# A change to a kernel

A Trainium2 kernel in raw Bass for eight cores. Each change is traced through the code before it is run; then its result is given, and at the end why.

## The inputs

From the reference program:

~~~python
kernel_name = 'mk_seq_postln_d1_jaxref_1024_0453b4'
def setup_inputs(seed: int = 0):
    np.random.seed(seed)
    _w = jnp.asarray
    def _L0_attn_setup():
        import jax, jax.numpy as jnp
        import numpy as np
        D_MODEL = 1024
        N_HEADS = 16
        D_LATENT = 256
        HEAD_DIM = D_MODEL // N_HEADS
        def apply_rope(x):
            B, T, H, D = x.shape
            inv_freq = 1.0 / 10000.0 ** (jnp.arange(0, D, 2, dtype=jnp.float32) / D)
            t = jnp.arange(T, dtype=jnp.float32)
            freqs = t[:, None] * inv_freq[None, :]
            sin_f = jnp.sin(freqs)[None, :, None, :]
            cos_f = jnp.cos(freqs)[None, :, None, :]
            x1, x2 = jnp.split(x, 2, axis=-1)
            return jnp.concatenate([x1 * cos_f - x2 * sin_f, x1 * sin_f + x2 * cos_f], axis=-1)
        key = jax.random.key(seed)
        ks = jax.random.split(key, 10)
        B, T = (4, 4096)
        s = lambda fan_in: 1.0 / np.sqrt(fan_in)
        return {'x': jax.random.normal(ks[0], (B, T, D_MODEL), dtype=jnp.float32), 'Wq': jax.random.normal(ks[1], (D_MODEL, D_MODEL), dtype=jnp.float32) * s(D_MODEL), 'bq': jnp.zeros((D_MODEL,), jnp.float32), 'Wdown': jax.random.normal(ks[2], (D_MODEL, D_LATENT), dtype=jnp.float32) * s(D_MODEL), 'bdown': jnp.zeros((D_LATENT,), jnp.float32), 'Wup': jax.random.normal(ks[3], (D_LATENT, 2 * D_MODEL), dtype=jnp.float32) * s(D_LATENT), 'bup': jnp.zeros((2 * D_MODEL,), jnp.float32), 'Wout': jax.random.normal(ks[4], (D_MODEL, D_MODEL), dtype=jnp.float32) * s(D_MODEL), 'bout': jnp.zeros((D_MODEL,), jnp.float32)}
    _L0_attn_in = _L0_attn_setup()
    def _L0_ffn_setup():
        import jax, jax.numpy as jnp
        import numpy as np
        DIM = 1024
        HIDDEN = 3072
        SCALE = 1.0 / 127.0
        def _dequant(w_int, dtype):
            return w_int.astype(dtype) * jnp.asarray(SCALE, dtype)
        key = jax.random.key(seed)
        k_x, k_g, k_u, k_d = jax.random.split(key, 4)
        x = jax.random.normal(k_x, (4, 2048, DIM), dtype=jnp.float32)
        w_gate = jax.random.randint(k_g, (HIDDEN, DIM), -127, 128, dtype=jnp.int32)
        w_up = jax.random.randint(k_u, (HIDDEN, DIM), -127, 128, dtype=jnp.int32)
        w_down = jax.random.randint(k_d, (DIM, HIDDEN), -127, 128, dtype=jnp.int32)
        return {'x': x, 'w_gate': w_gate, 'w_up': w_up, 'w_down': w_down}
    _L0_ffn_in = _L0_ffn_setup()
    _d = {
        "L0_attn_x": _L0_attn_in["x"],
        "L0_attn_Wq": _L0_attn_in["Wq"],
        "L0_attn_bq": _L0_attn_in["bq"],
        "L0_attn_Wdown": _L0_attn_in["Wdown"],
        "L0_attn_bdown": _L0_attn_in["bdown"],
        "L0_attn_Wup": _L0_attn_in["Wup"],
        "L0_attn_bup": _L0_attn_in["bup"],
        "L0_attn_Wout": _L0_attn_in["Wout"],
        "L0_attn_bout": _L0_attn_in["bout"],
        "L0_ffn_w_gate": _L0_ffn_in["w_gate"],
        "L0_ffn_w_up": _L0_ffn_in["w_up"],
        "L0_ffn_w_down": _L0_ffn_in["w_down"],
    }
    _x0 = _d["L0_attn_x"]
    _d["L0_attn_x"] = jax.random.normal(jax.random.fold_in(jax.random.key(seed), 1), (4, 8192, 1024), dtype=_x0.dtype)
    del _x0
    return _d
~~~

## The kernel

This version passes the check below. Parts that the changes do not touch are left out, as marked.

~~~python
import contextlib
import itertools
import numpy as np
import ml_dtypes
import concourse.bass as bass
import concourse.mybir as mybir
from concourse.bass_utils import run_bass_kernel_spmd
F32 = mybir.dt.float32
BF16 = mybir.dt.bfloat16
I32 = mybir.dt.int32
AF = mybir.ActivationFunctionType
ALU = mybir.AluOpType
AX = mybir.AxisListType
NCORES = 8
D = 1024
NH = 16
HD = 64
DL = 256
FF = 3072
TPC = 4096
ST = 512
NST = TPC // ST
NCH = TPC // 128
NB = 4
NM = FF // 128
EPS = 1e-5
SCL_FF = 1.0 / (127.0 * 127.0)
FIRST = ["L0", "L1"] + [f"K{j}" for j in range(8)] + [f"Q{j}" for j in range(8)]
VALUES = [f"V{m}{n}" for m in range(4) for n in range(2)]
PART = {
    (0, 0): ["L0", "L1", "V00"], (0, 1): ["Q0", "V01"],
# ... lines 32 to 35 left out
PART0 = {
    (0, 0): VALUES, (0, 1): [],
    (1, 0): ["L0", "L1"], (1, 1): ["V00", "V01", "V10", "V11", "Q0", "Q1"],
    (2, 0): ["V20", "V21", "V30", "V31", "Q2"], (2, 1): ["K0", "K1", "K2", "Q3"],
    (3, 0): ["Q4", "K3", "Q5"], (3, 1): ["K4", "K5", "Q6", "K6", "Q7", "K7"],
}
LEAD = 5
def on_act(s, u):
    return {"L": 1, "V": 0, "Q": 2, "K": 0 if s and u in ("K5", "K7") else 2}[u[0]]
def on_dve(s, u):
    return {"L": 0, "V": 1, "Q": 0, "K": 2 - on_act(s, u)}[u[0]]
def build_units():
    units = [(0, u) for u in FIRST]
    span = {}
    for s in range(1, NST):
        for c in range(4):
            for part in range(2):
                a = len(units)
                units += [(0 if s == 1 and c == 0 else s, u) for u in (PART0 if s == 1 else PART)[c, part]]
                span[s - 1, c, part] = (a, len(units))
    act = list(itertools.accumulate(on_act(s, u) for s, u in units))
    dve = list(itertools.accumulate(on_dve(s, u) for s, u in units))
    return units, span, act, dve
def build_nc():
    nc = bass.Bass("TRN2", target_bir_lowering=False)
    xt_d = nc.dram_tensor("xt", [NST, 128, 8 * ST], F32, kind="ExternalInput")
    xr_d = nc.dram_tensor("xr", [TPC, D], F32, kind="ExternalInput")
    wq_d = nc.dram_tensor("wq", [128, 8192], F32, kind="ExternalInput")
    wd_d = nc.dram_tensor("wd", [128, 2048], F32, kind="ExternalInput")
    wupk_d = nc.dram_tensor("wupk", [128, 2048], F32, kind="ExternalInput")
    wupv_d = nc.dram_tensor("wupv", [128, 2048], F32, kind="ExternalInput")
    wout_d = nc.dram_tensor("wout", [128, 8192], F32, kind="ExternalInput")
    wgu_d = nc.dram_tensor("wgu", [NM, 128, 2048], I32, kind="ExternalInput")
    wdn_d = nc.dram_tensor("wdn", [128, NM * 1024], I32, kind="ExternalInput")
    bias_d = nc.dram_tensor("bias", [128, 37], F32, kind="ExternalInput")
    bv_d = nc.dram_tensor("bv", [128, 1024], F32, kind="ExternalInput")
    bo_d = nc.dram_tensor("bo", [128, 1024], F32, kind="ExternalInput")
    odd_d = nc.dram_tensor("odd", [128, 16], I32, kind="ExternalInput")
    y_d = nc.dram_tensor("y", [TPC, D], F32, kind="ExternalOutput")
    v_s = [nc.dram_tensor(f"v_s{i}", [128, 4096], BF16) for i in range(2)]
    x1_s = nc.dram_tensor("x1_s", [TPC, D], BF16)
    wgu_s = nc.dram_tensor("wgu_s", [NM, 128, 2048], BF16)
    units, span, act_upto, dve_upto = build_units()
    NU = len(units)
    place = {(s, u): n for n, (s, u) in enumerate(units)}
    done = [max(place[s, u] for u in FIRST) for s in range(NST)]
# ... lines 82 to 84 left out
    late = contextlib.ExitStack()
    early = contextlib.ExitStack()
    stage = contextlib.ExitStack()
    with ctx:
        def sb(name, shape, dt, where=ctx):
            return where.enter_context(nc.sbuf_tensor(name, shape, dt))
        def sem(name):
            return ctx.enter_context(nc.semaphore(name))
        bias = sb("bias_sb", [128, 37], F32)
        bq, bk, bl, parity = bias[:, 0:16], bias[:, 16:32], bias[:, 32:34], bias[:, 34:36]
# ... lines 95 to 98 left out
        rstd = [sb(f"rstd{i}", [128, 1], F32) for i in range(2)]
        ve = [sb(f"ve{i}", [128, 1], F32) for i in range(2)]
        nmr = [sb(f"nmr{i}", [128, 1], F32) for i in range(2)]
        wgu = [sb(f"wgu{i}", [128, 2048], BF16) for i in range(4)]
        x1t0 = sb("x1t0", [128, 8 * 1024], BF16)
        sil = [sb(f"sil{i}", [128, 512], BF16) for i in range(4)]
        th = [sb(f"th{i}", [128, 512], F32) for i in range(2)]
        qh0 = sb("qh0", [128, 4096], BF16, late)
        kh0 = sb("kh0", [128, 4096], BF16, late)
        xt_f = sb("xt_f", [128, 4096], F32, stage)
        wd_f = sb("wd_f", [128, 2048], F32, stage)
        wupk_f = sb("wupk_f", [128, 2048], F32, stage)
        wq_f = sb("wq_f", [128, 8192], F32, stage)
        stage.close()
        wout = sb("wout_sb", [128, 8192], BF16, late)
        vg = [sb(f"vg{i}", [128, 4096], BF16, late) for i in range(2)]
        xb = [sb(f"xb{i}", [128, 1024], F32, late) for i in range(4)]
        qh = [qh0, sb("qh1", [128, 4096], BF16, late)]
        kh = [kh0, sb("kh1", [128, 4096], BF16, late)]
# ... lines 118 to 124 left out
        pt = [sb(f"pt{i}", [128, 512], BF16, late) for i in range(2)]
        zb = [sb(f"zb{i}", [128, 2048], BF16, late) for i in range(2)]
        ot = [sb(f"ot{i}", [128, 1024], BF16, late) for i in range(2)]
        x1b = [sb(f"x1b{i}", [128, 1024], BF16, late) for i in range(2)]
        bo = sb("bo_sb", [128, 1024], F32, late)
        wq = sb("wq_sb", [128, 8192], BF16, early)
        wd = sb("wd_sb", [128, 2048], BF16, early)
        wupk = sb("wupk_sb", [128, 2048], BF16, early)
        wupv = sb("wupv_sb", [128, 2048], BF16, early)
        bv = sb("bv_sb", [128, 1024], F32, early)
        xt = [sb(f"xt{i}", [128, 8 * ST], BF16, early) for i in range(2)]
        lat = sb("lat", [128, 2 * ST], BF16, early)
        vst = sb("vst", [128, 4096], BF16, early)
# ... lines 138 to 147 left out
        sp_ = ctx.enter_context(nc.psum_tensor("sp", [128, 2048], F32))
        pj = [ctx.enter_context(nc.psum_tensor(f"pj{i}", [128, 512], F32)) for i in range(4)]
        c_ld, bv_ld, bo_ld = sem("c_ld"), sem("bv_ld"), sem("bo_ld")
        xt0_ld = [sem(f"xt0_ld{c}") for c in range(8)]
        wd_ld, wk_ld = [sem(f"wd_ld{i}") for i in range(2)], [sem(f"wk_ld{i}") for i in range(2)]
        wq_ld = [sem(f"wq_ld{j}") for j in range(8)]
        wv_ld, wo_ld = sem("wv_ld"), sem("wo_ld")
        xt_ld = [sem(f"xt_ld{i}") for i in range(2)]
        xr_ld = [sem(f"xr_ld{i}") for i in range(4)]
        v_st, v_ld = sem("v_st"), [sem(f"v_ld{i}") for i in range(2)]
# ... lines 158 to 161 left out
        x1t_ld = [sem(f"x1t_ld{i}") for i in range(2)]
        x1r_ld = [sem(f"x1r_ld{i}") for i in range(3)]
        y_st = [sem(f"y_st{i}") for i in range(3)]
        dve_cast = sem("dve_cast")
        pe_ring, pe_s, pe_av, pe_o = sem("pe_ring"), sem("pe_s"), sem("pe_av"), sem("pe_o")
        act_ring, dve_ring = sem("act_ring"), sem("dve_ring")
        act_pk, dve_pk, dve_max, dve_sub = sem("act_pk"), sem("dve_pk"), sem("dve_max"), sem("dve_sub")
        act_exp, dve_sum, dve_rec, dve_wz = sem("act_exp"), sem("dve_sum"), sem("dve_rec"), sem("dve_wz")
        pool_pr, dve_pt, dve_z, act_ot = sem("pool_pr"), sem("dve_pt"), sem("dve_z"), sem("act_ot")
        pool_zero, pool_xb = sem("pool_zero"), sem("pool_xb")
# ... lines 172 to 174 left out
        dve_h, pe_dn, dve_r2, act_y = sem("dve_h"), sem("pe_dn"), sem("dve_r2"), sem("act_y")
        spg = sp_[:, :].rearrange("p (n c t) -> p n c t", n=16, t=2)
        def sync_prog(sp):
            sp.dma_start(wd_f[:, 0:1024], wd_d[:, 0:1024]).then_inc(wd_ld[0], 16)
            for c in range(8):
                sp.dma_start(xt_f[:, c * ST:(c + 1) * ST], xt_d[0, :, c * ST:(c + 1) * ST]).then_inc(xt0_ld[c], 16)
            sp.dma_start(wd_f[:, 1024:2048], wd_d[:, 1024:2048]).then_inc(wd_ld[1], 16)
            for i in range(2):
                sp.dma_start(wupk_f[:, 1024 * i:1024 * (i + 1)],
                             wupk_d[:, 1024 * i:1024 * (i + 1)]).then_inc(wk_ld[i], 16)
            for j in range(8):
                sp.dma_start(wq_f[:, j * 1024:(j + 1) * 1024], wq_d[:, j * 1024:(j + 1) * 1024]).then_inc(wq_ld[j], 16)
            def rows(j):
                sp.dma_start(xb[j % 4][:, :], xr_d[128 * j:128 * (j + 1), :]).then_inc(xr_ld[j % 4], 16)
            def values_out(s):
                sp.wait_ge(dve_ring, dve_upto[vdone[s]])
                sp.dma_start(v_s[s % 2][:, :], vst[:, :]).then_inc(v_st, 16)
            def values_in(s):
                sp.wait_ge(v_st, 16 * (s + 1))
                if s >= 2:
                    sp.wait_ge(pe_av, 8 * (s - 1))
                sp.dma_start(vg[s % 2][:, :].rearrange("p (i e) -> p i e", i=16),
                             bass.AP(v_s[s % 2], 0, [[256, 128], [32768, 16], [1, 256]])).then_inc(v_ld[s % 2], 16)
            def gate_up(n):
                sp.dma_start(wgu[n % 4][:, :], wgu_s[n % NM, :, :]).then_inc(wgu_ld[n % 4], 16)
            sp.wait_ge(dve_cast, 20)
            for j in range(4):
                rows(j)
            values_out(0)
            values_in(0)
            for k in range(NCH + 3):
                s, c = divmod(k, 4)
                if c == 3 and s + 1 < NST:
# ... lines 208 to 213 left out
                        x1_st[(k - 3) % 2], 16)
                    if k + 1 < NCH:
                        rows(k + 1)
                if k == 13:
                    sp.wait_ge(x1_st[0], 16 * 4)
                    sp.wait_ge(x1_st[1], 16 * 4)
                    x1_block(sp, 0)
# ... lines 221 to 251 left out
        def x1_block(sp, b):
            if b >= 2:
                sp.wait_ge(pe_gu, 4 * NM * (b - 1))
            for q in range(2):
                t0 = 1024 * b + 512 * q
                sp.dma_start_transpose(
                    x1t[b % 2][:, :].rearrange("p (c t) -> p c t", c=8)[:, :, 512 * q:512 * q + 512],
                    x1_s[t0:t0 + 512, :]).then_inc(x1t_ld[b % 2], 16)
        def y_store(sp, n):
            sp.wait_ge(act_y, n + 1)
            sp.dma_start(y_d[128 * n:128 * (n + 1), :], yb[n % 3][:, :]).then_inc(y_st[n % 3], 16)
        def gpsimd_prog(gp):
            gp.memset(zb[0][:, :], 0.0).then_inc(pool_zero, 1)
            gp.memset(zb[1][:, :], 0.0).then_inc(pool_zero, 1)
            gp.wait_ge(dve_cast, 17)
            gp.dma_start(wupv[:, :], wupv_d[:, :]).then_inc(wv_ld, 16)
            gp.dma_start(bv[:, :], bv_d[:, :]).then_inc(bv_ld, 16)
            gp.dma_start(xt[1][:, :], xt_d[1, :, :]).then_inc(xt_ld[1], 16)
            gp.dma_start(bo[:, :], bo_d[:, :]).then_inc(bo_ld, 16)
            gp.dma_start(wout[:, :], wout_d[:, :]).then_inc(wo_ld, 16)
            gp.wait_ge(c_ld, 32)
            def norm(j):
                gp.wait_ge(dve_mv, j + 1)
                if j >= 2:
                    if j - 2 < NCH:
                        gp.wait_ge(act_x1, j - 1)
                    else:
                        gp.wait_ge(act_y, j - 1 - NCH)
                gp.tensor_scalar_add(ve[j % 2][:, :], mv[j % 2][:, 1:2], EPS).then_inc(pool_ve, 1)
                gp.wait_ge(pool_ve, j + 1)
                gp.tensor_tensor(rstd[j % 2][:, :], ve[j % 2][:, :], mhalf, ALU.pow).then_inc(pool_rs, 1)
                gp.wait_ge(pool_rs, j + 1)
                gp.tensor_scalar(nmr[j % 2][:, :], mv[j % 2][:, 0:1], -1.0, rstd[j % 2][:, :],
                                 ALU.mult, ALU.mult).then_inc(pool_nm, 1)
            for k in range(NCH + 3):
                s, c = divmod(k, 4)
                if k < NCH and c == 0 and s + 2 < NST:
                    gp.wait_ge(pe_ring, xdone[s] + 1)
                    gp.dma_start(xt[s % 2][:, :], xt_d[s + 2, :, :]).then_inc(xt_ld[s % 2], 16)
                if 2 <= k < 2 + NM:
                    gp.dma_start(wgu_s[k - 2, :, :], wgu_d[k - 2, :, :]).then_inc(wgu_cv, 16)
                if k >= 3:
                    norm(k - 3)
                if k < NCH:
                    gp.wait_ge(dve_wz, k + 1)
                    if k >= 2:
                        gp.wait_ge(dve_pt, k - 1)
                    gp.tensor_mul(
                        pr[k % 2][:, :].rearrange("p (n t g) -> p n t g", n=16, t=2),
                        ex[k % 2][:, :].rearrange("p (n g) -> p n g", n=16).unsqueeze(2).broadcast_to([128, 16, 2, 16]),
                        wz[k % 2][:, :].rearrange("p (n t) -> p n t", n=16).unsqueeze(3).broadcast_to([128, 16, 2, 16]),
                    ).then_inc(pool_pr, 1)
                    if k == 0:
                        gp.wait_ge(bo_ld, 16)
                    gp.wait_ge(xr_ld[k % 4], 16 * (k // 4 + 1))
                    gp.tensor_add(xb[k % 4][:, :], xb[k % 4][:, :], bo[:, :]).then_inc(pool_xb, 1)
            gp.wait_ge(pe_o, 2 * NCH)
            gp.wait_ge(act_x1, NCH)
            gp.wait_ge(x1_st[0], 16 * (NCH // 2))
            gp.wait_ge(x1_st[1], 16 * (NCH // 2))
            for i in range(12):
                gp.wait_ge(pe_gu, 4 * (LEAD + i))
                gp.dma_start(wdn[:, 2048 * i:2048 * (i + 1)], wdn_d[:, 2048 * i:2048 * (i + 1)]).then_inc(wdn_ld, 16)
            for j in range(NCH, 2 * NCH):
                norm(j)
        banks = [[sp_[:, 512 * i:512 * (i + 1)] for i in range(4)], [p[:, :] for p in pj]]
        def tensor_prog(pe):
            def unit(n):
                s, u = units[n]
                out = pj[n % 4]
                if n >= 4:
                    pe.wait_ge(act_ring, act_upto[n - 4])
                    if dve_upto[n - 4]:
                        pe.wait_ge(dve_ring, dve_upto[n - 4])
                if u == "L0" and s:
                    pe.wait_ge(xt_ld[s % 2], 16 * ((s + 1) // 2 if s % 2 else s // 2))
                if u[0] == "L":
                    m = int(u[1])
                    if s == 0 and m == 1:
                        pe.wait_ge(dve_cast, 10)
                    for c in range(8):
                        if s == 0 and m == 0:
                            pe.wait_ge(dve_cast, c + 2)
                        mm = pe.matmul(out[:, :], wd[:, m * 1024 + c * 128:m * 1024 + (c + 1) * 128],
                                       xt[s % 2][:, c * ST:(c + 1) * ST], start=(c == 0), stop=(c == 7))
                elif u[0] == "V":
                    m, half = int(u[1]), int(u[2])
                    pe.wait_ge(act_ring, act_upto[place[s, "L1"]])
                    if s == 0:
                        pe.wait_ge(wv_ld, 16)
                    for c in range(2):
                        mm = pe.matmul(out[:, :], lat[:, c * ST + m * 128:c * ST + (m + 1) * 128],
                                       wupv[:, c * 1024 + half * 512:c * 1024 + (half + 1) * 512],
                                       start=(c == 0), stop=(c == 1))
                else:
                    j, nc_ = int(u[1]), 8 if u[0] == "Q" else 2
                    w, src = (wq, xt[s % 2]) if u[0] == "Q" else (wupk, lat)
                    if s == 0:
                        pe.wait_ge(dve_cast, 13 + j if u[0] == "Q" else 11 + j // 4)
                    if u[0] == "K":
                        pe.wait_ge(act_ring, act_upto[place[s, "L1"]])
                    for par in range(2):
                        for c in range(nc_):
                            x4 = src[:, c * ST:(c + 1) * ST].rearrange("p (k z r) -> p z k r", k=4, z=2)
                            a = (j * nc_ + c) * 128 + 64 * par
                            for z in range(2):
                                mm = pe.matmul(out[64 * z:64 * z + 64, 256 * par:256 * (par + 1)], w[:, a:a + 64],
                                               x4[:, z], start=(c == 0), stop=(c == nc_ - 1))
                mm.then_inc(pe_ring, 1)
            def gate_up(n, i, bank):
                up, t = divmod(i, 2)
                for c in range(8):
                    mm = pe.matmul(bank[i], wgu[n % 4][:, up * 1024 + c * 128:up * 1024 + (c + 1) * 128],
                                   x1t[n // NM % 2][:, c * 1024 + 512 * t:c * 1024 + 512 * (t + 1)],
                                   start=(c == 0), stop=(c == 7))
                mm.then_inc(pe_gu, 1)
            def lead(m, i):
                if m == 0 and i == 0:
                    pe.wait_ge(x1t_ld[0], 32)
                    pe.wait_ge(act_ring, act_upto[-1])
                    pe.wait_ge(dve_ring, dve_upto[-1])
                if i == 0:
                    pe.wait_ge(wgu_ld[m % 4], 16 * (m // 4 + 1))
                if m:
                    pe.wait_ge(dve_ga if i < 2 else dve_h, 2 * (m - 1) + i % 2 + 1)
                gate_up(m, i, banks[1])
            for n in range(len(FIRST)):
                unit(n)
            for k in range(NCH + 2):
                s, c = divmod(k, 4)
                if k < NCH:
                    pe.wait_ge(act_ring, act_upto[done[s]])
                    if dve_upto[done[s]]:
                        pe.wait_ge(dve_ring, dve_upto[done[s]])
                    if k >= 1:
                        pe.wait_ge(act_pk, 4 * k)
                        pe.wait_ge(dve_pk, 4 * k)
# ... lines 389 to 392 left out
                    for g in range(8):
                        for hf in range(2):
                            a = (8 * c + g) * 128
                            mm = pe.matmul(sp_[:, (8 * hf + g) * 128:(8 * hf + g + 1) * 128],
                                           qh[s % 2][64 * hf:64 * hf + 64, a:a + 128],
                                           kh[s % 2][64 * hf:64 * hf + 64, a:a + 128], start=True, stop=True)
                    mm.then_inc(pe_s, 1)
                if (s, c, 0) in span:
                    for n in range(*span[s, c, 0]):
# ... lines 402 to 405 left out
                if 1 <= k <= NCH:
# ... lines 407 to 411 left out
                    pe.wait_ge(v_ld[sj % 2], 16 * (sj // 2 + 1))
                    pe.wait_ge(dve_z, 4 * (j + 1))
                    if j >= 1:
                        pe.wait_ge(act_ot, 2 * j)
                    z4 = zb[j % 2][:, :].rearrange("p (n q e) -> p n q e", n=16, q=4)
                    for hf in range(2):
                        for g in range(8):
                            i8 = 8 * hf + g
                            for par in range(2):
                                mm = pe.matmul(
                                    sp_[64 * par:64 * par + 64, 1024 + 512 * hf + 64 * g:1024 + 512 * hf + 64 * (g + 1)],
                                    vg[sj % 2][:, i8 * 256 + cj * 64:i8 * 256 + cj * 64 + 64],
                                    z4[:, i8, :, 16 * par:16 * par + 16], start=True, stop=True)
                        mm.then_inc(pe_av, 1)
                if k >= 2:
                    j = k - 2
                    if j == 0:
                        pe.wait_ge(wo_ld, 16)
                    if k < NCH:
                        pe.wait_ge(act_pk, 4 * (k + 1))
                        pe.wait_ge(dve_pk, 4 * (k + 1))
# ... lines 433 to 478 left out
        def head_of(buf, par, j):
            return buf[:, :].rearrange("p (m e) -> p m e", e=32)[:, :, 16 * par + 2 * j:16 * par + 2 * j + 2]
        def head_in(bank, par):
            return bank[:, 256 * par:256 * (par + 1)].rearrange("p (m e) -> p m e", e=2)
        def scalar_prog(act):
# ... lines 484 to 487 left out
            def unit(n):
                s, u = units[n]
                if u[0] == "V":
                    return
                act.wait_ge(pe_ring, n + 1)
                if u[0] == "L":
                    m = int(u[1])
                    if s and m == 0:
                        act.wait_ge(pe_ring, max(done[s - 1], vdone[s - 1]) + 1)
                    act.activation(lat[:, m * ST:(m + 1) * ST], pj[n % 4][:, :], AF.Identity,
                                   bias=bl[:, m:m + 1]).then_inc(act_ring, 1)
                    return
                j = int(u[1])
                if j == 0 and s >= 2:
                    act.wait_ge(pe_s, 4 * (s - 1))
                buf, b_ = (kh, bk) if u[0] == "K" else (qh, bq)
                for par in range(on_act(s, u)):
                    act.activation(head_of(buf[s % 2], par, j), head_in(pj[n % 4], par), AF.Identity,
                                   bias=b_[:, 8 * par + j:8 * par + j + 1]).then_inc(act_ring, 1)
            def tanh(m, t):
                act.wait_ge(pe_gu, 4 * m + t + 1)
                if m:
                    act.wait_ge(dve_h, 2 * (m - 1) + t + 1)
                act.activation(th[t][:, :], banks[1][t], AF.Tanh, scale=0.5 / 127.0).then_inc(act_th, 1)
            for n in range(len(FIRST)):
                unit(n)
            for k in range(NCH + 3):
                s, c = divmod(k, 4)
                part = [n for n in range(*span[s, c, 0])] if (s, c, 0) in span else []
                if k < NCH:
                    act.wait_ge(pe_s, k + 1)
                    if k >= 2:
                        act.wait_ge(dve_sub, k - 1)
                    for q in range(4):
                        act.activation(s1[k % 2][32 * q:32 * q + 32, :].rearrange("p (n g) -> p n g", n=16),
                                       spg[32 * q:32 * q + 32, :, 16 * q:16 * q + 16, 0],
                                       AF.Copy).then_inc(act_pk, 1)
                    first = [n for n in part if units[n][1][0] != "V"][:1]
                    for n in first:
# ... lines 527 to 531 left out
                    for n in part:
                        if n not in first:
                            unit(n)
                if k - (NCH - 4) in range(LEAD):
                    for t in range(2):
                        tanh(k - (NCH - 4), t)
                if 1 <= k <= NCH:
# ... lines 539 to 541 left out
                    for hf in range(2):
                        act.wait_ge(pe_av, 2 * j + hf + 1)
                        act.activation(
                            ot[j % 2][:, :].rearrange("p (j z m e) -> p z m j e", j=8, z=2, e=2)[:, hf],
                            sp_[:, 1024 + 512 * hf:1024 + 512 * (hf + 1)].rearrange("p (m j e) -> p m j e", j=8, e=2),
                            AF.Copy).then_inc(act_ot, 1)
                if k >= 3:
                    j = k - 3
# ... lines 550 to 572 left out
                    act.activation(yb[n % 3][:, :], yb[n % 3][:, :], AF.Identity, bias=nmr[j % 2][:, :],
                                   scale=rstd[j % 2][:, :]).then_inc(act_y, 1)
        def vector_prog(v):
            pieces = ([(wd_ld[0], wd, wd_f, 0, 1024)]
                      + [(xt0_ld[c], xt[0], xt_f, c * ST, (c + 1) * ST) for c in range(8)]
                      + [(wd_ld[1], wd, wd_f, 1024, 2048)]
                      + [(wk_ld[i], wupk, wupk_f, 1024 * i, 1024 * (i + 1)) for i in range(2)]
                      + [(wq_ld[j], wq, wq_f, 1024 * j, 1024 * (j + 1)) for j in range(8)])
            for landed, dst, src, a, b in pieces:
                v.wait_ge(landed, 16)
                v.tensor_copy(dst[:, a:b], src[:, a:b]).then_inc(dve_cast, 1)
            v.wait_ge(c_ld, 32)
            v.wait_ge(bv_ld, 16)
            def unit(n):
                s, u = units[n]
                if not on_dve(s, u):
                    return
                if u[0] == "V":
                    m, half = int(u[1]), int(u[2])
                    if s and m == 0 and half == 0:
                        v.wait_ge(v_st, 16 * s)
                    v.wait_ge(pe_ring, n + 1)
                    v.tensor_add(
                        vst[:, :].rearrange("p (g m d) -> p g m d", g=16, m=4)[:, 8 * half:8 * half + 8, m, :],
                        pj[n % 4][:, :].rearrange("p (g d) -> p g d", g=8),
                        bv[:, 512 * half:512 * (half + 1)].rearrange("p (g d) -> p g d", g=8)).then_inc(dve_ring, 1)
                    return
                j = int(u[1])
                if s >= 2:
                    v.wait_ge(pe_s, 4 * (s - 1))
                v.wait_ge(pe_ring, n + 1)
                for par in range(2):
                    v.tensor_scalar(head_of(kh[s % 2], par, j), head_in(pj[n % 4], par),
                                    bk[:, 8 * par + j:8 * par + j + 1], None, ALU.add).then_inc(dve_ring, 1)
            def norm(j, src):
                for i in range(2):
                    v.wait_ge(dve_res if j < NCH else dve_r2, 2 * (j % NCH) + i + 1)
                    if j >= 2:
                        v.wait_ge(dve_mv, j - 1)
                    v.bn_stats(st6[j % 2][:, 6 * i:6 * i + 6], src[:, 512 * i:512 * (i + 1)]).then_inc(dve_bn, 1)
                v.wait_ge(dve_bn, 2 * j + 2)
                if j >= 2:
                    v.wait_ge(pool_nm, j - 1)
                v.bn_aggr(mv[j % 2][:, :], st6[j % 2][:, :]).then_inc(dve_mv, 1)
            def lead(m, t):
                v.wait_ge(act_th, 2 * m + t + 1)
                v.scalar_tensor_tensor(th[t][:, :], th[t][:, :], 1.0, banks[1][t], ALU.add, ALU.mult).then_inc(dve_ga, 1)
                v.wait_ge(dve_ga, 2 * m + t + 1)
                v.wait_ge(pe_gu, 4 * m + 2 + t + 1)
                if m == 0:
                    v.wait_ge(pe_s, NCH - 4)
                v.scalar_tensor_tensor(h[:, m * 1024 + 512 * t:m * 1024 + 512 * (t + 1)], th[t][:, :], 0.5 / 127.0,
                                       banks[1][2 + t], ALU.mult, ALU.mult).then_inc(dve_h, 1)
            v.wait_ge(pool_zero, 2)
            for k in range(NCH + 3):
                s, c = divmod(k, 4)
                i = k % 2
                if k < NCH:
# ... lines 631 to 638 left out
                    v.tensor_reduce(mx[i][:, :], s3, AX.X, ALU.max).then_inc(dve_max, 1)
                    v.wait_ge(dve_max, k + 1)
                    v.tensor_sub(s3, s3, mx[i][:, :].unsqueeze(2).broadcast_to([128, 16, 16])).then_inc(dve_sub, 1)
                    if (s, c, 0) in span:
                        for n in range(*span[s, c, 0]):
                            unit(n)
                if k >= 3:
                    norm(k - 3, xb[(k - 3) % 4])
                if k < NCH:
                    v.wait_ge(act_exp, k + 1)
                    v.tensor_reduce(sm[i][:, :], e3, AX.X, ALU.add).then_inc(dve_sum, 1)
                    v.wait_ge(dve_sum, k + 1)
                    v.reciprocal(rz[i][:, :], sm[i][:, :]).then_inc(dve_rec, 1)
# ... lines 652 to 654 left out
                    v.tensor_mul(wz[i][:, :].rearrange("p (n t) -> p n t", n=16),
                                 rz[i][:, :].unsqueeze(2).broadcast_to([128, 16, 2]),
                                 parity.unsqueeze(1).broadcast_to([128, 16, 2])).then_inc(dve_wz, 1)
                if k - (NCH - 4) in range(LEAD):
                    for t in range(2):
                        lead(k - (NCH - 4), t)
                if k < NCH:
                    v.wait_ge(pool_pr, k + 1)
                    if k >= 2:
                        v.wait_ge(dve_z, 4 * (k - 1))
                    v.transpose(pt[i][:, :], pr[i][:, :]).then_inc(dve_pt, 1)
                if 2 <= k < NCH + 2:
                    j = k - 2
                    v.wait_ge(pool_xb, j + 1)
                    for n in range(2):
                        v.wait_ge(pe_o, 2 * j + n + 1)
                        v.tensor_add(xb[j % 4][:, 512 * n:512 * (n + 1)], sp_[:, 512 * n:512 * (n + 1)],
                                     xb[j % 4][:, 512 * n:512 * (n + 1)]).then_inc(dve_res, 1)
                if k < NCH:
                    v.wait_ge(dve_pt, k + 1)
                    if k >= 2:
                        v.wait_ge(pe_av, 2 * (k - 1))
                    for q in range(4):
                        v.tensor_copy(
                            zb[i][32 * q:32 * q + 32, :].rearrange("p (n e) -> p n e", n=16)[:, :, 32 * q:32 * q + 32],
                            pt[i][32 * q:32 * q + 32, :].rearrange("p (n e) -> p n e", n=16)).then_inc(dve_z, 1)
                    if (s, c, 1) in span:
                        for n in range(*span[s, c, 1]):
                            unit(n)
# ... lines 684 to 717 left out
def _lhsT_pieces(W):
    K, M = W.shape
    kc, mt = K // 128, M // 128
    return np.ascontiguousarray(
        W.reshape(kc, 128, mt, 128).transpose(1, 2, 0, 3).reshape(128, mt * kc * 128))
def _rhs_pieces(W):
    K, N = W.shape
    return np.ascontiguousarray(W.reshape(K // 128, 128, N).transpose(1, 0, 2).reshape(128, K // 128 * N))
def kernel(L0_attn_x, L0_attn_Wq, L0_attn_bq, L0_attn_Wdown, L0_attn_bdown,
# ... lines 727 to 736 left out
    bo = np.asarray(L0_attn_bout, dtype=np.float32)
# ... lines 738 to 745 left out
    bk = np.ascontiguousarray(bu3[:, :HD]).reshape(D)
    bv = np.ascontiguousarray(bu3[order, HD:]).reshape(D)
    bias = np.zeros((128, 37), dtype=np.float32)
    for half in range(2):
# ... lines 750 to 760 left out
    common = dict(
        wq=_lhsT_pieces(Wq), wd=_lhsT_pieces(Wd), wupk=_lhsT_pieces(wk), wupv=_rhs_pieces(wv),
        wout=_rhs_pieces(Wo), wgu=wgu, wdn=_rhs_pieces(np.ascontiguousarray(wdn.T)),
        bias=bias, bv=np.ascontiguousarray(np.tile(bv[None, :], (128, 1))),
        bo=np.ascontiguousarray(np.tile(bo[None, :], (128, 1))), odd=odd,
# ... lines 766 to 781 left out
~~~

## The check

Each version is built for the chip and then run in the instruction-level simulator with its race detector on. The run must end, and the outputs must be finite and agree with the reference within bounds. A version can fail by a data race, a semaphore race, a deadlock, NaN or inf, wrong values, a read of memory that it has not written, or a refusal by the build. The simulator fills memory that was never written with NaN and refuses most reads of bytes that still belong to an earlier tile.

## Change 1, to the kernel above

~~~diff
--- before.py
+++ after.py
@@ -25,7 +25,7 @@
 NM = FF // 128
 EPS = 1e-5
 SCL_FF = 1.0 / (127.0 * 127.0)
-FIRST = ["L0", "L1"] + [f"K{j}" for j in range(8)] + [f"Q{j}" for j in range(8)]
+FIRST = [f"Q{j}" for j in range(8)] + ["L0", "L1"] + [f"K{j}" for j in range(8)]
 VALUES = [f"V{m}{n}" for m in range(4) for n in range(2)]
 PART = {
     (0, 0): ["L0", "L1", "V00"], (0, 1): ["Q0", "V01"],
@@ -36,14 +36,12 @@
 PART0 = {
     (0, 0): VALUES, (0, 1): [],
     (1, 0): ["L0", "L1"], (1, 1): ["V00", "V01", "V10", "V11", "Q0", "Q1"],
-    (2, 0): ["V20", "V21", "V30", "V31", "Q2"], (2, 1): ["K0", "K1", "K2", "Q3"],
+    (2, 0): ["Q2", "V20", "V21", "V30", "V31"], (2, 1): ["K0", "K1", "K2", "Q3"],
     (3, 0): ["Q4", "K3", "Q5"], (3, 1): ["K4", "K5", "Q6", "K6", "Q7", "K7"],
 }
 LEAD = 5
-def on_act(s, u):
-    return {"L": 1, "V": 0, "Q": 2, "K": 0 if s and u in ("K5", "K7") else 2}[u[0]]
-def on_dve(s, u):
-    return {"L": 0, "V": 1, "Q": 0, "K": 2 - on_act(s, u)}[u[0]]
+def on_act(u):
+    return {"L": 1, "V": 0, "Q": 2, "K": 2}[u[0]]
 def build_units():
     units = [(0, u) for u in FIRST]
     span = {}
@@ -53,8 +51,8 @@
                 a = len(units)
                 units += [(0 if s == 1 and c == 0 else s, u) for u in (PART0 if s == 1 else PART)[c, part]]
                 span[s - 1, c, part] = (a, len(units))
-    act = list(itertools.accumulate(on_act(s, u) for s, u in units))
-    dve = list(itertools.accumulate(on_dve(s, u) for s, u in units))
+    act = list(itertools.accumulate(on_act(u) for _, u in units))
+    dve = list(itertools.accumulate(u[0] == "V" for _, u in units))
     return units, span, act, dve
 def build_nc():
     nc = bass.Bass("TRN2", target_bir_lowering=False)
@@ -85,6 +83,7 @@
     late = contextlib.ExitStack()
     early = contextlib.ExitStack()
     stage = contextlib.ExitStack()
+    stage0 = contextlib.ExitStack()
     with ctx:
         def sb(name, shape, dt, where=ctx):
             return where.enter_context(nc.sbuf_tensor(name, shape, dt))
@@ -99,6 +98,8 @@
         rstd = [sb(f"rstd{i}", [128, 1], F32) for i in range(2)]
         ve = [sb(f"ve{i}", [128, 1], F32) for i in range(2)]
         nmr = [sb(f"nmr{i}", [128, 1], F32) for i in range(2)]
+        wupv_f = sb("wupv_f", [128, 2048], F32, stage0)
+        stage0.close()
         wgu = [sb(f"wgu{i}", [128, 2048], BF16) for i in range(4)]
         x1t0 = sb("x1t0", [128, 8 * 1024], BF16)
         sil = [sb(f"sil{i}", [128, 512], BF16) for i in range(4)]
@@ -148,10 +149,12 @@
         sp_ = ctx.enter_context(nc.psum_tensor("sp", [128, 2048], F32))
         pj = [ctx.enter_context(nc.psum_tensor(f"pj{i}", [128, 512], F32)) for i in range(4)]
         c_ld, bv_ld, bo_ld = sem("c_ld"), sem("bv_ld"), sem("bo_ld")
-        xt0_ld = [sem(f"xt0_ld{c}") for c in range(8)]
+        xt0_ld = [sem(f"xt0_ld{c}") for c in range(4)]
+        xt1_ld = [sem(f"xt1_ld{i}") for i in range(2)]
         wd_ld, wk_ld = [sem(f"wd_ld{i}") for i in range(2)], [sem(f"wk_ld{i}") for i in range(2)]
         wq_ld = [sem(f"wq_ld{j}") for j in range(8)]
-        wv_ld, wo_ld = sem("wv_ld"), sem("wo_ld")
+        wv_ld = [sem(f"wv_ld{i}") for i in range(2)]
+        wo_ld = [sem(f"wo_ld{j}") for j in range(8)]
         xt_ld = [sem(f"xt_ld{i}") for i in range(2)]
         xr_ld = [sem(f"xr_ld{i}") for i in range(4)]
         v_st, v_ld = sem("v_st"), [sem(f"v_ld{i}") for i in range(2)]
@@ -162,7 +165,7 @@
         x1t_ld = [sem(f"x1t_ld{i}") for i in range(2)]
         x1r_ld = [sem(f"x1r_ld{i}") for i in range(3)]
         y_st = [sem(f"y_st{i}") for i in range(3)]
-        dve_cast = sem("dve_cast")
+        dve_cast, pool_cast, act_cast = sem("dve_cast"), sem("pool_cast"), sem("act_cast")
         pe_ring, pe_s, pe_av, pe_o = sem("pe_ring"), sem("pe_s"), sem("pe_av"), sem("pe_o")
         act_ring, dve_ring = sem("act_ring"), sem("dve_ring")
         act_pk, dve_pk, dve_max, dve_sub = sem("act_pk"), sem("dve_pk"), sem("dve_max"), sem("dve_sub")
@@ -175,15 +178,20 @@
         dve_h, pe_dn, dve_r2, act_y = sem("dve_h"), sem("pe_dn"), sem("dve_r2"), sem("act_y")
         spg = sp_[:, :].rearrange("p (n c t) -> p n c t", n=16, t=2)
         def sync_prog(sp):
-            sp.dma_start(wd_f[:, 0:1024], wd_d[:, 0:1024]).then_inc(wd_ld[0], 16)
-            for c in range(8):
-                sp.dma_start(xt_f[:, c * ST:(c + 1) * ST], xt_d[0, :, c * ST:(c + 1) * ST]).then_inc(xt0_ld[c], 16)
-            sp.dma_start(wd_f[:, 1024:2048], wd_d[:, 1024:2048]).then_inc(wd_ld[1], 16)
-            for i in range(2):
-                sp.dma_start(wupk_f[:, 1024 * i:1024 * (i + 1)],
-                             wupk_d[:, 1024 * i:1024 * (i + 1)]).then_inc(wk_ld[i], 16)
+            for c in range(4):
+                sp.dma_start(xt_f[:, c * 1024:(c + 1) * 1024], xt_d[0, :, c * 1024:(c + 1) * 1024]).then_inc(xt0_ld[c], 16)
             for j in range(8):
                 sp.dma_start(wq_f[:, j * 1024:(j + 1) * 1024], wq_d[:, j * 1024:(j + 1) * 1024]).then_inc(wq_ld[j], 16)
+            for landed, dst, src in ((wd_ld, wd_f, wd_d), (wk_ld, wupk_f, wupk_d), (wv_ld, wupv_f, wupv_d)):
+                for i in range(2):
+                    sp.dma_start(dst[:, 1024 * i:1024 * (i + 1)], src[:, 1024 * i:1024 * (i + 1)]).then_inc(landed[i], 16)
+            sp.dma_start(bv[:, :], bv_d[:, :]).then_inc(bv_ld, 16)
+            sp.wait_ge(dve_cast, 16)
+            for i, dst in enumerate((wd_f, wupk_f)):
+                sp.dma_start(dst[:, :], xt_d[1, :, 2048 * i:2048 * (i + 1)]).then_inc(xt1_ld[i], 16)
+            for j in range(8):
+                sp.dma_start(wq_f[:, j * 1024:(j + 1) * 1024], wout_d[:, j * 1024:(j + 1) * 1024]).then_inc(wo_ld[j], 16)
+            sp.dma_start(bo[:, :], bo_d[:, :]).then_inc(bo_ld, 16)
             def rows(j):
                 sp.dma_start(xb[j % 4][:, :], xr_d[128 * j:128 * (j + 1), :]).then_inc(xr_ld[j % 4], 16)
             def values_out(s):
@@ -197,11 +205,12 @@
                              bass.AP(v_s[s % 2], 0, [[256, 128], [32768, 16], [1, 256]])).then_inc(v_ld[s % 2], 16)
             def gate_up(n):
                 sp.dma_start(wgu[n % 4][:, :], wgu_s[n % NM, :, :]).then_inc(wgu_ld[n % 4], 16)
-            sp.wait_ge(dve_cast, 20)
+            values_out(0)
+            sp.wait_ge(pool_cast, 4)
+            values_in(0)
             for j in range(4):
+                sp.wait_ge(act_cast, j + 1)
                 rows(j)
-            values_out(0)
-            values_in(0)
             for k in range(NCH + 3):
                 s, c = divmod(k, 4)
                 if c == 3 and s + 1 < NST:
@@ -214,7 +223,7 @@
                         x1_st[(k - 3) % 2], 16)
                     if k + 1 < NCH:
                         rows(k + 1)
-                if k == 13:
+                if k == NCH - 8:
                     sp.wait_ge(x1_st[0], 16 * 4)
                     sp.wait_ge(x1_st[1], 16 * 4)
                     x1_block(sp, 0)
@@ -263,12 +272,11 @@
         def gpsimd_prog(gp):
             gp.memset(zb[0][:, :], 0.0).then_inc(pool_zero, 1)
             gp.memset(zb[1][:, :], 0.0).then_inc(pool_zero, 1)
-            gp.wait_ge(dve_cast, 17)
-            gp.dma_start(wupv[:, :], wupv_d[:, :]).then_inc(wv_ld, 16)
-            gp.dma_start(bv[:, :], bv_d[:, :]).then_inc(bv_ld, 16)
-            gp.dma_start(xt[1][:, :], xt_d[1, :, :]).then_inc(xt_ld[1], 16)
-            gp.dma_start(bo[:, :], bo_d[:, :]).then_inc(bo_ld, 16)
-            gp.dma_start(wout[:, :], wout_d[:, :]).then_inc(wo_ld, 16)
+            for i, src in enumerate((wd_f, wupk_f)):
+                gp.wait_ge(xt1_ld[i], 16)
+                for c in range(2):
+                    a = 2048 * i + 1024 * c
+                    gp.tensor_copy(xt[1][:, a:a + 1024], src[:, 1024 * c:1024 * (c + 1)]).then_inc(pool_cast, 1)
             gp.wait_ge(c_ld, 32)
             def norm(j):
                 gp.wait_ge(dve_mv, j + 1)
@@ -290,8 +298,6 @@
                     gp.dma_start(xt[s % 2][:, :], xt_d[s + 2, :, :]).then_inc(xt_ld[s % 2], 16)
                 if 2 <= k < 2 + NM:
                     gp.dma_start(wgu_s[k - 2, :, :], wgu_d[k - 2, :, :]).then_inc(wgu_cv, 16)
-                if k >= 3:
-                    norm(k - 3)
                 if k < NCH:
                     gp.wait_ge(dve_wz, k + 1)
                     if k >= 2:
@@ -301,10 +307,14 @@
                         ex[k % 2][:, :].rearrange("p (n g) -> p n g", n=16).unsqueeze(2).broadcast_to([128, 16, 2, 16]),
                         wz[k % 2][:, :].rearrange("p (n t) -> p n t", n=16).unsqueeze(3).broadcast_to([128, 16, 2, 16]),
                     ).then_inc(pool_pr, 1)
-                    if k == 0:
+                if k >= 3:
+                    norm(k - 3)
+                if 1 <= k <= NCH:
+                    j = k - 1
+                    if j == 0:
                         gp.wait_ge(bo_ld, 16)
-                    gp.wait_ge(xr_ld[k % 4], 16 * (k // 4 + 1))
-                    gp.tensor_add(xb[k % 4][:, :], xb[k % 4][:, :], bo[:, :]).then_inc(pool_xb, 1)
+                    gp.wait_ge(xr_ld[j % 4], 16 * (j // 4 + 1))
+                    gp.tensor_add(xb[j % 4][:, :], xb[j % 4][:, :], bo[:, :]).then_inc(pool_xb, 1)
             gp.wait_ge(pe_o, 2 * NCH)
             gp.wait_ge(act_x1, NCH)
             gp.wait_ge(x1_st[0], 16 * (NCH // 2))
@@ -323,22 +333,22 @@
                     pe.wait_ge(act_ring, act_upto[n - 4])
                     if dve_upto[n - 4]:
                         pe.wait_ge(dve_ring, dve_upto[n - 4])
-                if u == "L0" and s:
-                    pe.wait_ge(xt_ld[s % 2], 16 * ((s + 1) // 2 if s % 2 else s // 2))
+                if u == "L0" and s == 1:
+                    pe.wait_ge(pool_cast, 4)
+                elif u == "L0" and s:
+                    pe.wait_ge(xt_ld[s % 2], 16 * (s // 2))
                 if u[0] == "L":
                     m = int(u[1])
-                    if s == 0 and m == 1:
-                        pe.wait_ge(dve_cast, 10)
+                    if s == 0:
+                        pe.wait_ge(dve_cast, 13 + m)
                     for c in range(8):
-                        if s == 0 and m == 0:
-                            pe.wait_ge(dve_cast, c + 2)
                         mm = pe.matmul(out[:, :], wd[:, m * 1024 + c * 128:m * 1024 + (c + 1) * 128],
                                        xt[s % 2][:, c * ST:(c + 1) * ST], start=(c == 0), stop=(c == 7))
                 elif u[0] == "V":
                     m, half = int(u[1]), int(u[2])
                     pe.wait_ge(act_ring, act_upto[place[s, "L1"]])
                     if s == 0:
-                        pe.wait_ge(wv_ld, 16)
+                        pe.wait_ge(dve_cast, 18)
                     for c in range(2):
                         mm = pe.matmul(out[:, :], lat[:, c * ST + m * 128:c * ST + (m + 1) * 128],
                                        wupv[:, c * 1024 + half * 512:c * 1024 + (half + 1) * 512],
@@ -347,7 +357,7 @@
                     j, nc_ = int(u[1]), 8 if u[0] == "Q" else 2
                     w, src = (wq, xt[s % 2]) if u[0] == "Q" else (wupk, lat)
                     if s == 0:
-                        pe.wait_ge(dve_cast, 13 + j if u[0] == "Q" else 11 + j // 4)
+                        pe.wait_ge(dve_cast, 5 + j if u[0] == "Q" else 15 + j // 4)
                     if u[0] == "K":
                         pe.wait_ge(act_ring, act_upto[place[s, "L1"]])
                     for par in range(2):
@@ -381,8 +391,6 @@
                 s, c = divmod(k, 4)
                 if k < NCH:
                     pe.wait_ge(act_ring, act_upto[done[s]])
-                    if dve_upto[done[s]]:
-                        pe.wait_ge(dve_ring, dve_upto[done[s]])
                     if k >= 1:
                         pe.wait_ge(act_pk, 4 * k)
                         pe.wait_ge(dve_pk, 4 * k)
@@ -426,7 +434,7 @@
                 if k >= 2:
                     j = k - 2
                     if j == 0:
-                        pe.wait_ge(wo_ld, 16)
+                        pe.wait_ge(act_cast, 8)
                     if k < NCH:
                         pe.wait_ge(act_pk, 4 * (k + 1))
                         pe.wait_ge(dve_pk, 4 * (k + 1))
@@ -501,7 +509,9 @@
                 if j == 0 and s >= 2:
                     act.wait_ge(pe_s, 4 * (s - 1))
                 buf, b_ = (kh, bk) if u[0] == "K" else (qh, bq)
-                for par in range(on_act(s, u)):
+                if u == "Q0" and s == 1:
+                    act.wait_ge(act_cast, 8)
+                for par in range(2):
                     act.activation(head_of(buf[s % 2], par, j), head_in(pj[n % 4], par), AF.Identity,
                                    bias=b_[:, 8 * par + j:8 * par + j + 1]).then_inc(act_ring, 1)
             def tanh(m, t):
@@ -532,6 +542,11 @@
                     for n in part:
                         if n not in first:
                             unit(n)
+                    if k == 0:
+                        for j in range(8):
+                            act.wait_ge(wo_ld[j], 16)
+                            act.activation(wout[:, j * 1024:(j + 1) * 1024], wq_f[:, j * 1024:(j + 1) * 1024],
+                                           AF.Copy).then_inc(act_cast, 1)
                 if k - (NCH - 4) in range(LEAD):
                     for t in range(2):
                         tanh(k - (NCH - 4), t)
@@ -573,11 +588,11 @@
                     act.activation(yb[n % 3][:, :], yb[n % 3][:, :], AF.Identity, bias=nmr[j % 2][:, :],
                                    scale=rstd[j % 2][:, :]).then_inc(act_y, 1)
         def vector_prog(v):
-            pieces = ([(wd_ld[0], wd, wd_f, 0, 1024)]
-                      + [(xt0_ld[c], xt[0], xt_f, c * ST, (c + 1) * ST) for c in range(8)]
-                      + [(wd_ld[1], wd, wd_f, 1024, 2048)]
+            pieces = ([(xt0_ld[c], xt[0], xt_f, c * 1024, (c + 1) * 1024) for c in range(4)]
+                      + [(wq_ld[j], wq, wq_f, 1024 * j, 1024 * (j + 1)) for j in range(8)]
+                      + [(wd_ld[i], wd, wd_f, 1024 * i, 1024 * (i + 1)) for i in range(2)]
                       + [(wk_ld[i], wupk, wupk_f, 1024 * i, 1024 * (i + 1)) for i in range(2)]
-                      + [(wq_ld[j], wq, wq_f, 1024 * j, 1024 * (j + 1)) for j in range(8)])
+                      + [(wv_ld[i], wupv, wupv_f, 1024 * i, 1024 * (i + 1)) for i in range(2)])
             for landed, dst, src, a, b in pieces:
                 v.wait_ge(landed, 16)
                 v.tensor_copy(dst[:, a:b], src[:, a:b]).then_inc(dve_cast, 1)
@@ -585,25 +600,16 @@
             v.wait_ge(bv_ld, 16)
             def unit(n):
                 s, u = units[n]
-                if not on_dve(s, u):
+                if u[0] != "V":
                     return
-                if u[0] == "V":
-                    m, half = int(u[1]), int(u[2])
-                    if s and m == 0 and half == 0:
-                        v.wait_ge(v_st, 16 * s)
-                    v.wait_ge(pe_ring, n + 1)
-                    v.tensor_add(
-                        vst[:, :].rearrange("p (g m d) -> p g m d", g=16, m=4)[:, 8 * half:8 * half + 8, m, :],
-                        pj[n % 4][:, :].rearrange("p (g d) -> p g d", g=8),
-                        bv[:, 512 * half:512 * (half + 1)].rearrange("p (g d) -> p g d", g=8)).then_inc(dve_ring, 1)
-                    return
-                j = int(u[1])
-                if s >= 2:
-                    v.wait_ge(pe_s, 4 * (s - 1))
+                m, half = int(u[1]), int(u[2])
+                if s and m == 0 and half == 0:
+                    v.wait_ge(v_st, 16 * s)
                 v.wait_ge(pe_ring, n + 1)
-                for par in range(2):
-                    v.tensor_scalar(head_of(kh[s % 2], par, j), head_in(pj[n % 4], par),
-                                    bk[:, 8 * par + j:8 * par + j + 1], None, ALU.add).then_inc(dve_ring, 1)
+                v.tensor_add(
+                    vst[:, :].rearrange("p (g m d) -> p g m d", g=16, m=4)[:, 8 * half:8 * half + 8, m, :],
+                    pj[n % 4][:, :].rearrange("p (g d) -> p g d", g=8),
+                    bv[:, 512 * half:512 * (half + 1)].rearrange("p (g d) -> p g d", g=8)).then_inc(dve_ring, 1)
             def norm(j, src):
                 for i in range(2):
                     v.wait_ge(dve_res if j < NCH else dve_r2, 2 * (j % NCH) + i + 1)
@@ -639,9 +645,6 @@
                     v.tensor_reduce(mx[i][:, :], s3, AX.X, ALU.max).then_inc(dve_max, 1)
                     v.wait_ge(dve_max, k + 1)
                     v.tensor_sub(s3, s3, mx[i][:, :].unsqueeze(2).broadcast_to([128, 16, 16])).then_inc(dve_sub, 1)
-                    if (s, c, 0) in span:
-                        for n in range(*span[s, c, 0]):
-                            unit(n)
                 if k >= 3:
                     norm(k - 3, xb[(k - 3) % 4])
                 if k < NCH:
@@ -655,6 +658,9 @@
                     v.tensor_mul(wz[i][:, :].rearrange("p (n t) -> p n t", n=16),
                                  rz[i][:, :].unsqueeze(2).broadcast_to([128, 16, 2]),
                                  parity.unsqueeze(1).broadcast_to([128, 16, 2])).then_inc(dve_wz, 1)
+                    if (s, c, 0) in span:
+                        for n in range(*span[s, c, 0]):
+                            unit(n)
                 if k - (NCH - 4) in range(LEAD):
                     for t in range(2):
                         lead(k - (NCH - 4), t)
@@ -663,21 +669,22 @@
                     if k >= 2:
                         v.wait_ge(dve_z, 4 * (k - 1))
                     v.transpose(pt[i][:, :], pr[i][:, :]).then_inc(dve_pt, 1)
-                if 2 <= k < NCH + 2:
-                    j = k - 2
-                    v.wait_ge(pool_xb, j + 1)
-                    for n in range(2):
+                for n in range(2):
+                    if 2 <= k < NCH + 2:
+                        j = k - 2
+                        v.wait_ge(pool_xb, j + 1)
                         v.wait_ge(pe_o, 2 * j + n + 1)
                         v.tensor_add(xb[j % 4][:, 512 * n:512 * (n + 1)], sp_[:, 512 * n:512 * (n + 1)],
                                      xb[j % 4][:, 512 * n:512 * (n + 1)]).then_inc(dve_res, 1)
+                    if k < NCH:
+                        v.wait_ge(dve_pt, k + 1)
+                        if k >= 2:
+                            v.wait_ge(pe_av, 2 * (k - 1))
+                        for q in range(2 * n, 2 * n + 2):
+                            v.tensor_copy(
+                                zb[i][32 * q:32 * q + 32, :].rearrange("p (n e) -> p n e", n=16)[:, :, 32 * q:32 * q + 32],
+                                pt[i][32 * q:32 * q + 32, :].rearrange("p (n e) -> p n e", n=16)).then_inc(dve_z, 1)
                 if k < NCH:
-                    v.wait_ge(dve_pt, k + 1)
-                    if k >= 2:
-                        v.wait_ge(pe_av, 2 * (k - 1))
-                    for q in range(4):
-                        v.tensor_copy(
-                            zb[i][32 * q:32 * q + 32, :].rearrange("p (n e) -> p n e", n=16)[:, :, 32 * q:32 * q + 32],
-                            pt[i][32 * q:32 * q + 32, :].rearrange("p (n e) -> p n e", n=16)).then_inc(dve_z, 1)
                     if (s, c, 1) in span:
                         for n in range(*span[s, c, 1]):
                             unit(n)
~~~

### Trace

1. The hunks in order.
   - `FIRST` becomes Q0-7, L0, L1, K0-7; `PART0[2,0]` puts Q2 first; all K work moves to ACT.
   - `wupv_f` is staged under `wgu`. `xt0_ld`, `wv_ld` and `wo_ld` are resized; `xt1_ld`, `pool_cast` and `act_cast` are new.
   - sync: new load order, reuse of `wd_f`, `wupk_f` and `wq_f`, new waits before `values_in(0)` and `rows`, `x1_block(sp, 0)` at k=24.
   - Pool: casts `xt[1]`; `pr` now precedes `norm`; the `xb` add lags by one.
   - PE: new cast counts, `act_cast` before out-projection, one `dve_ring` wait gone.
   - ACT: casts `wout` at k=0; `Q0` of s=1 waits.
   - DVE: new cast list, V units after `wz`, residual and `zb` copies interleaved.

2. Overlays. The stage holds `xt_f` 16 KiB, `wd_f` 8, `wupk_f` 8, `wq_f` 32: 64 KiB in all. From the same base, `late` places `wout` 16 over `xt_f`, `vg[0]` over `wd_f`, `vg[1]` over `wupk_f`, `xb[0..3]` at 4 KiB each over `wq_f` columns 0-4095, then `qh1` and `kh1` over the rest. Again 64 KiB, so `bo`, `bv` and `zb` lie beyond the stage, and early loads into `bv` and `bo` do not hit it.

3. Cast counts. `pieces` gives xt 1-4, wq 5-12, wd 13-14, wupk 15-16, wupv 17-18. PE waits `5 + j` for Q (piece j is columns 1024j onward), `13 + m` for L, `15 + j // 4` for K (K3 ends at column 1024), 18 for V. Q0 at 5 has all four xt pieces. Every count names its own last producer.

4. Do the second loads overwrite staging still being read? `sp.wait_ge(dve_cast, 16)` covers every reader of `xt_f`, `wq_f`, `wd_f` and `wupk_f`. Only `wupv_f` is still in use, and it is not reloaded there. `wgu[0]` and `wgu[1]` cover it, but `gate_up` follows `values_out(0)` on sync; that waits for V31, whose PE matmul waited `dve_cast` 18. Ordered.

5. Readers of the second loads.
   - `vg[0]` over `wd_f`: `values_in(0)` follows `pool_cast` 4, the last Pool read of both halves; `values_in(1)` comes later on sync.
   - `xb[j]` over `wq_f` piece j: `sp.wait_ge(act_cast, j + 1)` precedes `rows(j)`. ACT is strict FIFO, so count j+1 means piece j.
   - `qh1` and `kh1` over pieces 4-7: `act.wait_ge(act_cast, 8)` stands before Q0 of s=1, and the K units follow it on ACT.
   - `wout` over `xt_f`: each ACT write waits `wo_ld[j]`, whose DMA was issued after `dve_cast` 16.

   Each new semaphore element has one DMA. The new sync DMAs are F32 to F32, so they put no cast through HWDGE; the Trainium skill page on DMA ties casts to SWDGE. The Pool and ACT casts are SBUF to SBUF and legal.

6. `xt` counts. s=1 uses `pool_cast` 4. For s=2, 3, 4, 7, `16 * (s // 2)` gives 16, 16, 32, 48. `xt_ld[1]` loses its first load, and s=3 now takes its first 16. They match.

7. Could `xt[0]` be overwritten too soon? At k=0 Pool waits `pe_ring` for `xdone[0] + 1`, then loads `xt_d[2]`. With the new order L0 and L1 are places 8 and 9, Q7 is place 7. An `xdone` built as a maximum over L and Q gives 9; one naming Q7 alone would give 7 and leave L0 and L1 unprotected, as nothing else on Pool orders them. The defining lines are left out; the printed `done` takes a maximum over `FIRST`. This stays open and cannot carry a failure.

8. The moved V units. Does ACT's `first` unit depend on a V that DVE now does after `act_exp(k)`? In PART0 `(2,0)`, Q2 was fifth, so its ring predecessor was V20 in the same part. Now the run is V00 V01 V10 V11 Q0 Q1 Q2, and Q2 needs V10, finished in k=1. `(1,0)` L0 is place 26 and needs 22, V20 of s=0, done in k=0. `(3,0)` Q4 needs K0. `(0,0)` steady begins with L0. VALUES has no ACT unit; place 22 waits for V00, which DVE reaches after `wz(0)`, itself needing scores already issued. The remaining PART rows are left out.

9. Start-up cycle. `values_out(0)` needs DVE V31, hence exp(0), which needs no sync work after it. ACT's k=0 casts need `wo_ld`, issued before `values_out(0)`. `rows` then waits on those casts, and DVE first needs `xb` at k=2. No cycle appears.

10. Pool order. At k it does `pr(k)`, `norm(k-3)`, `xb` add j=k-1. `pr(k)` needs `dve_wz` k+1; DVE's `wz` needs exp(k), which precedes ACT's x1 work for k-3. `norm` needs DVE's norm at the same k, earlier than `wz`. DVE residual j=k-2 needs the add of Pool iteration k-1. At k=32 the add takes j=31 with `xr_ld[3]` at 128: eight loads. Nothing waits backwards.

11. DVE interleave. Half n of `pe_o` is awaited, then two `zb` quarters; total `dve_z` stays 4 per k. The `pe_av` 2(k-1) and `dve_pt` k+1 waits precede each pair, so both sides keep their protection. PE's AV at k needs `dve_z` 4k from iteration k-1, not this one.

12. Removed waits. The PE `dve_ring` wait before scores covered K5/K7 on DVE; ACT now writes them and `act_upto[done[s]]` covers that. For s>=2 ACT's j=0 unit waits `pe_s`, and later K units share that FIFO. L0 of s=1 still waits `max(done, vdone)`, place 25, before rewriting `lat`.

13. `x1_block(sp, 0)` at k=24 needs eight stores, long issued; PE lead work depends on `lead`'s `x1t_ld[0]` 32. DVE and ACT begin tanh and lead at k=28, after it. The exact PE placement is left out, but the later issue closes no printed cycle.

14. Forecast. The printed lines are consistent. The riskiest new access is the row load into `xb` over reloaded `wq_f`, closed by `sp.wait_ge(act_cast, j + 1)`. The remaining doubt is `xdone[0]` under the new `FIRST`, where a data race would come first. A pass is the likelier result.

Verdict before the run: it passes the check (chance of passing: 75 in 100).

### Result

The version passed the check. It also gave the right result on a Trainium2 chip.

## Why change 1 passed

A near version deadlocked:

~~~text
DeadlockException: Deadlock detected!
simulate(): machine quiescent with 5 timeline(s) still parked — deadlock:
  Core 0: DVE waits for ACT, ACT waits for PE, PE waits for DVE.
  Core 0: DVE is stuck at I-13963 (EventSemaphore, just before kernel.py:652): act_exp (Sem169) is 2 and must be >= 3. ACT I-12319 (Activation, kernel.py:541) would add 1, but comes 5 instructions after I-12314, where ACT is stuck; 29 more instructions would add to it.
[cut]
~~~

From that version to this one:

~~~diff
--- before.py
+++ after.py
@@ -37,5 +37,5 @@
     (0, 0): VALUES, (0, 1): [],
     (1, 0): ["L0", "L1"], (1, 1): ["V00", "V01", "V10", "V11", "Q0", "Q1"],
-    (2, 0): ["V20", "V21", "V30", "V31", "Q2"], (2, 1): ["K0", "K1", "K2", "Q3"],
+    (2, 0): ["Q2", "V20", "V21", "V30", "V31"], (2, 1): ["K0", "K1", "K2", "Q3"],
     (3, 0): ["Q4", "K3", "Q5"], (3, 1): ["K4", "K5", "Q6", "K6", "Q7", "K7"],
 }
~~~

The place where this change could most easily have broken is part (0, 2, 0), run at k=2. The change moves DVE's V units from after `dve_sub` to after `wz`, hence behind `v.wait_ge(act_exp, k + 1)`. ACT still takes the part's first non-V unit ahead of its other units. The exponential itself is in left-out lines, and the message agrees that it comes after that unit.

PE gates unit n on unit n-4. The part starts at place 34. In the near version V20 is 34 and Q2 is 38, so PE's Q2 waits for `dve_upto[34]`, that is for DVE's V20. V20 sits behind `act_exp` 3, and ACT reaches that exponential only after Q2.

The message shows this ring: DVE waits with `act_exp` 2 against 3, and ACT is parked five instructions before the activation that would add 1. ACT waiting for Q2's `pe_ring` is likely, as the message does not name that wait.

With `["Q2", "V20", "V21", "V30", "V31"]` Q2 is place 34 and needs place 30, V10, which DVE finishes in part 1 of k=1. The kernel before the change kept the old order safely because DVE ran its units before waiting for `act_exp`. The rule comes from the code: an n-4 predecessor must not lie behind a wait on its successor.

The trace in hindsight. The forecast was right. Step 8 decided it: it saw that Q2's "ring predecessor was V20 in the same part" and that Q2 now needs V10; recounted, places 38 against 34 before and 34 against 30 now. Step 7 rested on the left-out `xdone` lines and left L0 and L1 open; the passing run reports no race there in the simulator. Steps 8, 10 and 13 also leaned on left-out PART rows, ACT's exponential and x1 work, and PE's lead placement. The run met no deadlock from them, and the chip gave the right result.

To carry over. When an engine's drain of a ring slot moves behind a wait on another engine, recount each unit's n-4 predecessor and check that none lies behind work which waits for that unit.
